# A change to a kernel

A Trainium2 kernel in Tile for eight cores. Each change is traced through the code before it is run; then its result is given, and at the end why.

## The inputs

From the reference program:

~~~python
kernel_name = 'mk_xattn_ffn_d1_seqx_r4_301bf4'
~~~

The reference program's inputs, by name, type and shape, before any split over the cores:

~~~text
x: bfloat16 [4, 512, 512]
ctx_1024: bfloat16 [4, 512, 256]
L0_xattn_Wq: bfloat16 [128, 256]
L0_xattn_bq: bfloat16 [128]
L0_xattn_Wk: bfloat16 [128, 256]
L0_xattn_bk: bfloat16 [128]
L0_ffn_gate_w: bfloat16 [512, 1536]
L0_ffn_up_w: bfloat16 [512, 1536]
L0_ffn_down_w: bfloat16 [1536, 512]
L0_ffn_gate_scale: bfloat16 [1536]
L0_ffn_up_scale: bfloat16 [1536]
L0_ffn_down_scale: bfloat16 [512]
~~~

## The kernel

This version passes the check below.

~~~python
from concourse import mybir
from concourse.libnrt import (
    TRN2_NUM_CORES_PER_NODE,
    PhysicalAddress,
    get_dma_mask_from_physical,
    logical_to_physical_core_id,
)
from concourse.masks import make_identity
BF = mybir.dt.bfloat16
F32 = mybir.dt.float32
U16 = mybir.dt.uint16
ALU = mybir.AluOpType
ACTF = mybir.ActivationFunctionType
AX = mybir.AxisListType
ET = mybir.EngineType
GROUPS = [list(range(8))]
NODE = TRN2_NUM_CORES_PER_NODE
PIECES = [(0, 0, 256), (0, 256, 256), (1, 0, 256), (1, 256, 128), (1, 384, 128)]
def route_to_rank0(arm):
    rank = arm.logical % 8
    phys0 = logical_to_physical_core_id(arm.logical - rank, arm.node_id_4, trn_type="TRN2")
    return rank, PhysicalAddress.from_phys(phys0), get_dma_mask_from_physical(arm.pa.phys, phys0)
def input_shard_spec():
    ab = ("core_a", "core_b")
    return {
        "x": (ab, "hbm", None),
        "ctx_1024": (ab, None, None),
        "L0_ffn_gate_w": (ab, "hbm"),
        "L0_ffn_up_w": (ab, "hbm"),
        "L0_ffn_down_w": (ab, "hbm"),
    }
def kernel(tc, ins, outs):
    nc = tc.nc
    out = outs[0]
    x_d, ctx_d = ins["x"], ins["ctx_1024"]
    gw_d, uw_d, dw_d = ins["L0_ffn_gate_w"], ins["L0_ffn_up_w"], ins["L0_ffn_down_w"]
    v, a, g, pe = nc.vector, nc.scalar, nc.gpsimd, nc.tensor
    with tc.sbuf_pool(name="sb", bufs=1) as sb, tc.psum_pool(name="ps", bufs=1) as ps, tc.manual_schedule(
        engines={ET.PE, ET.DVE, ET.Activation, ET.Pool, ET.SP}
    ):
        def S(shape, dt, name):
            return sb.tile(shape, dt, name=name)
        def P(shape, dt, tag, bufs):
            return ps.tile(shape, dt, tag=tag, bufs=bufs, name="ps_" + tag)
        ctx_sb = S([128, 4, 256], BF, "ctx_sb")
        wqk_sb = S([128, 2, 256], BF, "wqk_sb")
        bqk = S([1, 2, 128], BF, "bqk")
        ones = S([1, 1], BF, "ones")
        rows = S([24, 128], BF, "rows")
        x_sb = S([128, 2, 512], BF, "x_sb")
        gw = S([128, 768], BF, "gw")
        uw = S([128, 768], BF, "uw")
        dw = S([128, 3, 256], BF, "dw")
        dsc = S([128, 512], BF, "dsc")
        ident = S([128, 128], BF, "ident")
        mhalf = S([128, 1], F32, "mhalf")
        warm = S([128, 512], BF, "warm")
        order = [(0, 0), (1, 0), (0, 1), (1, 1), (0, 2), (1, 2), (2, 0), (2, 1), (2, 2)]
        mine = [[S([128, 256], BF, f"m{w}{c}") for c in range(3)] for w in range(3)]
        allw = [[S([128, 8, 256], BF, f"aw{w}{c}") for c in range(3)] for w in range(3)]
        oall = [S([128, 7, n], BF, f"oa{q}") for q, (_, _, n) in enumerate(PIECES)]
        ob = [S([128, n], BF, f"ob{q}") for q, (_, _, n) in enumerate(PIECES)]
        cc_cm = tc.collective(
            replica_groups=GROUPS,
            sems=9 + len(PIECES),
            shared_outs=[allw[w][c][:] for w, c in order] + [o[:] for o in oall],
        )
        cc = cc_cm.__enter__()
        inc = [0]
        def send(i, dst, src):
            inc[0] = cc.remote_dma_broadcast_einops(dst[:], src[:], remote_sem=cc.sems[i], repeat="R p f -> S p R f")
        def send_w(i):
            w, c = order[i]
            send(i, allw[w][c], mine[w][c])
        ctx_v = ctx_d[0].rearrange("(k p) c -> p k c", p=128)
        rowv = lambda name: ins[name].rearrange("(o d) -> o d", o=1)
        nc.sync.dma_start(out=ctx_sb[:, 0:2, :], in_=ctx_v[:, 0:2, :])
        nc.sync.dma_start(out=wqk_sb[:, 1, :], in_=ins["L0_xattn_Wk"][:, :])
        nc.sync.dma_start(out=ctx_sb[:, 2:4, :], in_=ctx_v[:, 2:4, :])
        nc.sync.dma_start(out=wqk_sb[:, 0, :], in_=ins["L0_xattn_Wq"][:, :])
        for j in range(2):
            nc.sync.dma_start(out=x_sb[:, j, :], in_=x_d[0, j * 128:(j + 1) * 128, :])
        nc.sync.dma_start(out=gw[:, 0:256], in_=gw_d[:, 0:256])
        nc.sync.dma_start(out=uw[:, 0:256], in_=uw_d[:, 0:256])
        nc.sync.dma_start(out=gw[:, 256:768], in_=gw_d[:, 256:768])
        nc.sync.dma_start(out=uw[:, 256:768], in_=uw_d[:, 256:768])
        nc.sync.dma_start(out=dw[:], in_=dw_d.rearrange("(k p) c -> p k c", p=128))
        v.memset(warm[:], 0.0)
        v.memset(ones[:], 1.0)
        g.dma_start(out=bqk[:, 1, :], in_=rowv("L0_xattn_bk"))
        make_identity(nc, ident[:])
        g.memset(mhalf[:], -0.5)
        g.dma_start(out=rows[0:12, :], in_=ins["L0_ffn_gate_scale"].rearrange("(o d) -> o d", d=128))
        g.dma_start(out=rows[12:24, :], in_=ins["L0_ffn_up_scale"].rearrange("(o d) -> o d", d=128))
        g.dma_start(
            out=dsc[:], in_=ins["L0_ffn_down_scale"].rearrange("(o d) -> o d", o=1).broadcast_to([128, 512])
        )
        edum = S([1, 1], F32, "edum")
        a.activation(out=edum[:], in_=warm[0:1, 0:1], func=ACTF.Exp)
        a.dma_start(out=bqk[:, 0, :], in_=rowv("L0_xattn_bq"))
        def warmup(n, cols=128, tag="x", bufs=4):
            wps = P([128, 512], F32, tag, bufs)
            for _ in range(n):
                pe.matmul(wps[:, 0:cols], lhsT=warm[:, 0:128], rhs=warm[:, 0:cols], start=True, stop=True)
        warmup(4, 512, "t", 2)
        ex = [S([128, 768], BF, f"ex{w}") for w in range(3)]
        wfull = (gw[:], uw[:], dw[:].rearrange("p k c -> p (k c)"))
        def quant_exp(w, c0, c1):
            cs = slice(c0 * 256, c1 * 256)
            v.tensor_scalar(out=ex[w][:, cs].bitcast(U16), in0=wfull[w][:, cs].bitcast(U16), scalar1=0x7F80, scalar2=None, op0=ALU.bitwise_and)
            v.tensor_scalar(out=ex[w][:, cs], in0=ex[w][:, cs], scalar1=2.0 ** -6, scalar2=24.0, op0=ALU.max, op1=ALU.mult)
        def quant_round(eng, w, c):
            t = sb.tile([128, 256], BF, tag="qt", bufs=3, name="qt")
            e = ex[w][:, c * 256:(c + 1) * 256]
            eng.tensor_tensor(out=t[:], in0=wfull[w][:, c * 256:(c + 1) * 256], in1=e, op=ALU.add)
            eng.tensor_tensor(out=mine[w][c][:], in0=t[:], in1=e, op=ALU.subtract)
        def stats_rstd(mv, name):
            rstd = S([128, 1], F32, name)
            v.tensor_scalar(out=mv[:, 1:2], in0=mv[:, 1:2], scalar1=1e-5, scalar2=None, op0=ALU.add)
            g.tensor_tensor(out=rstd[:], in0=mv[:, 1:2], in1=mhalf[:], op=ALU.pow)
            return rstd
        st1 = S([128, 2, 6], F32, "st1")
        mv1 = [S([128, 2], F32, f"mv1{j}") for j in range(2)]
        rst1 = []
        xn = S([128, 2, 512], BF, "xn")
        def ln1_stats(j):
            v.bn_stats(out=st1[:, j, :], in_=x_sb[:, j, :])
        def ln1_aggr(j):
            v.bn_aggr(out=mv1[j][:], in_=st1[:, j, :])
            rst1.append(stats_rstd(mv1[j], f"rstd1{j}"))
        ctxT = S([128, 2, 512], BF, "ctxT")
        wT = S([128, 2, 2, 128], BF, "wT")
        qkT = S([128, 2, 512], BF, "qkT")
        bqf = S([128, 2], F32, "bqf")
        copy = lambda eng: v.tensor_copy if eng == 0 else a.copy
        def ctx_T(h, eng):
            p = P([128, 2, 256], BF, "t", 2)
            for nk in range(2):
                for ck in range(2):
                    pe.transpose(p[:, ck, nk * 128:(nk + 1) * 128], ctx_sb[:, 2 * h + nk, ck * 128:(ck + 1) * 128], ident[:])
            copy(eng)(out=ctxT[:, :, h * 256:(h + 1) * 256], in_=p[:])
        def w_T(w, eng):
            p = P([128, 2, 128], BF, "a", 2)
            for ck in range(2):
                pe.transpose(p[:, ck, :], wqk_sb[:, w, ck * 128:(ck + 1) * 128], ident[:])
            copy(eng)(out=wT[:, w, :, :], in_=p[:])
        def proj(w, h):
            p = P([128, 256], F32, "x", 4)
            for ck in range(2):
                pe.matmul(p[:], lhsT=wT[:, w, ck, :], rhs=ctxT[:, ck, h * 256:(h + 1) * 256], start=ck == 0, stop=ck == 1)
            return p
        def proj_ev(p, w, h, eng):
            o = qkT[:, w, h * 256:(h + 1) * 256]
            if eng == 0:
                v.tensor_scalar(out=o, in0=p[:], scalar1=bqf[:, w:w + 1], scalar2=None, op0=ALU.add)
            else:
                a.activation(out=o, in_=p[:], func=ACTF.Identity, bias=bqf[:, w:w + 1])
        ctx_T(0, 0)
        w_T(1, 1)
        ctx_T(1, 0)
        w_T(0, 1)
        warmup(1, 256)
        bps = P([128, 2], F32, "t", 2)
        for w in (1, 0):
            pe.matmul(bps[:, w:w + 1], lhsT=bqk[:, w, :], rhs=ones[:], start=True, stop=True)
        v.tensor_copy(out=bqf[:], in_=bps[:])
        ln1_stats(0)
        ln1_stats(1)
        k0 = proj(1, 0)
        k1 = proj(1, 1)
        q0 = proj(0, 0)
        q1 = proj(0, 1)
        proj_ev(k0, 1, 0, 1)
        proj_ev(k1, 1, 1, 0)
        proj_ev(q0, 0, 0, 1)
        proj_ev(q1, 0, 1, 0)
        attnT = S([128, 4, 512], BF, "attnT")
        xnT = S([128, 4, 256], BF, "xnT")
        eng_e = {}
        e_s = {}
        def energy(mt):
            p = P([128, 512], F32, *(("a", 2) if mt < 2 else ("x", 4)))
            pe.matmul(p[:], lhsT=qkT[:, 0, mt * 128:(mt + 1) * 128], rhs=qkT[:, 1, :], start=True, stop=True)
            eng_e[mt] = p
        def rowmax(mt):
            nmax = S([128, 1], F32, f"nmax{mt}")
            v.tensor_reduce(out=nmax[:], in_=eng_e[mt][:], axis=AX.X, op=ALU.max, negate=True)
            e = S([128, 512], BF, f"e{mt}")
            ssum = S([128, 1], F32, f"ssum{mt}")
            a.activation(out=e[:], in_=eng_e[mt][:], func=ACTF.Exp, bias=nmax[:], accum_out=ssum[:])
            e_s[mt] = (e, ssum)
        rs_s = [S([128, 1], F32, f"rs{mt}") for mt in range(4)]
        def recip(mt):
            v.reciprocal(out=rs_s[mt][:], in_=e_s[mt][1][:])
        def norm(mt):
            e, ssum = e_s[mt]
            en = S([128, 512], BF, f"en{mt}")
            v.tensor_scalar(out=en[:], in0=e[:], scalar1=rs_s[mt][:], scalar2=None, op0=ALU.mult)
            p = P([128, 4, 128], BF, "a" if mt == 2 else "t", 2)
            for nk in range(4):
                pe.transpose(p[:, nk, :], en[:, nk * 128:(nk + 1) * 128], ident[:])
            return p
        def evac(mt, p, eng):
            copy(eng)(out=attnT[:, :, mt * 128:(mt + 1) * 128], in_=p[:])
        x2p = [[None, None], [None, None]]
        def residual(j, hh):
            x2p[j][hh] = P([128, 256], F32, "x", 4)
            pe.matmul(x2p[j][hh][:], lhsT=ident[:], rhs=x_sb[:, j, hh * 256:(hh + 1) * 256], start=True, stop=False)
        def xm(j, mt):
            for nk in range(4):
                pe.matmul(
                    x2p[j][mt // 2][:, (mt % 2) * 128:(mt % 2 + 1) * 128], lhsT=xnT[:, nk, j * 128:(j + 1) * 128],
                    rhs=attnT[:, nk, mt * 128:(mt + 1) * 128], start=False, stop=(mt % 2 == 1 and nk == 3),
                )
        xn = S([128, 2, 512], BF, "xn")
        def ln1_norm(j):
            v.tensor_scalar(out=xn[:, j, :], in0=x_sb[:, j, :], scalar1=mv1[j][:, 0:1], scalar2=rst1[j][:], op0=ALU.subtract, op1=ALU.mult)
        def xn_T(j):
            p = P([128, 4, 128], BF, "a", 2)
            for nk in range(4):
                pe.transpose(p[:, nk, :], xn[:, j, nk * 128:(nk + 1) * 128], ident[:])
            a.copy(out=xnT[:, :, j * 128:(j + 1) * 128], in_=p[:])
        st2 = S([128, 2, 2, 6], F32, "st2")
        mv2 = [S([128, 2], F32, f"mv2{j}") for j in range(2)]
        rst2 = [None, None]
        xc = S([128, 2, 512], BF, "xc")
        hs = [slice(0, 256), slice(256, 512)]
        dgl = [S([128, 128], BF, f"dgl{j}") for j in range(2)]
        xlT = S([128, 2, 4, 128], BF, "xlT")
        def ln2_stats(j, hh):
            v.bn_stats(out=st2[:, j, hh, :], in_=x2p[j][hh][:])
        def ln2_rstd(j):
            v.bn_aggr(out=mv2[j][:], in_=st2[:, j, :, :])
            rst2[j] = stats_rstd(mv2[j], f"rstd2{j}")
        def ln2_center(j, hh):
            a.activation(out=xc[:, j, hs[hh]], in_=x2p[j][hh][:], func=ACTF.Identity, bias=mv2[j][:, 0:1], scale=-1.0)
        def ln2_diag(j):
            v.tensor_scalar(out=dgl[j][:], in0=ident[:], scalar1=rst2[j][:], scalar2=-1.0, op0=ALU.mult, op1=ALU.mult)
        def ln2_T(j, eng0=0):
            for k2 in range(2):
                p = P([128, 2, 128], F32, ("t", "a")[k2], 2)
                for hk in range(2):
                    pe.matmul(p[:, hk, :], lhsT=xc[:, j, (2 * k2 + hk) * 128:(2 * k2 + hk + 1) * 128], rhs=dgl[j][:], start=True, stop=True)
                copy(k2 or eng0)(out=xlT[:, j, 2 * k2:2 * k2 + 2, :], in_=p[:])
        for mt in range(4):
            energy(mt)
        kp = P([128, 256], F32, "x", 4)
        def keep(n):
            for _ in range(n):
                pe.matmul(kp[:], lhsT=warm[:, 0:128], rhs=warm[:, 0:256], start=True, stop=True)
        keep(22)
        ln1_aggr(0)
        quant_exp(0, 0, 1)
        rowmax(0)
        rowmax(1)
        rowmax(2)
        recip(0)
        rowmax(3)
        quant_round(g, 0, 0)
        send_w(0)
        pt0 = norm(0)
        evac(0, pt0, 1)
        recip(1)
        ln1_norm(0)
        xn_T(0)
        pt1 = norm(1)
        evac(1, pt1, 1)
        recip(2)
        quant_exp(1, 0, 1)
        quant_round(g, 1, 0)
        send_w(1)
        pt2 = norm(2)
        recip(3)
        residual(0, 0)
        residual(0, 1)
        evac(2, pt2, 0)
        pt3 = norm(3)
        sdum = S([128, 1], F32, "sdum")
        a.activation(out=sdum[:], in_=mhalf[:], func=ACTF.Silu)
        xm(0, 0)
        xm(0, 1)
        ln1_aggr(1)
        evac(3, pt3, 0)
        xm(0, 2)
        xm(0, 3)
        quant_exp(0, 1, 2)
        ln2_stats(0, 0)
        quant_exp(1, 1, 2)
        ln2_stats(0, 1)
        ln2_rstd(0)
        ln2_center(0, 0)
        ln2_center(0, 1)
        sc = S([128, 24], F32, "sc")
        p = P([128, 24], BF, "t", 2)
        pe.transpose(p[:], rows[:], ident[:24, :24])
        keep(5)
        quant_round(v, 0, 1)
        send_w(2)
        v.tensor_copy(out=sc[:], in_=p[:])
        ln2_diag(0)
        ln2_T(0)
        quant_round(g, 1, 1)
        send_w(3)
        residual(1, 0)
        residual(1, 1)
        x2 = S([128, 2, 512], F32, "x2")
        fT = S([128, 2, 12, 128], BF, "fT")
        its = [it for c in range(3) for it in (2 * c, 2 * c + 1, 6 + 2 * c, 7 + 2 * c)]
        waited = set()
        def need(w, c):
            i = order.index((w, c))
            if i not in waited:
                waited.add(i)
                cc.wait_inc(cc.sems[i], inc[0], acquire=[allw[w][c][:]])
        def gate_up(j, it):
            half, c, o = it // 6, (it % 6) // 2, (it % 2) * 128
            need(0, c)
            need(1, c)
            pg = P([128, 128], F32, "a", 2)
            pu = P([128, 128], F32, "t", 2)
            for w, pp in ((0, pg), (1, pu)):
                for hk in range(4):
                    pe.matmul(pp[:], lhsT=allw[w][c][:, hk * 2 + half, o:o + 128], rhs=xlT[:, j, hk, :], start=hk == 0, stop=hk == 3)
            s = sb.tile([128, 128], BF, tag="s", bufs=3, name="s")
            a.activation(out=s[:], in_=pg[:], func=ACTF.Silu, scale=sc[:, it:it + 1])
            v.scalar_tensor_tensor(out=fT[:, j, it, :], in0=pu[:], scalar=sc[:, 12 + it:13 + it], in1=s[:], op0=ALU.mult, op1=ALU.mult)
        def keep_x2(j, hh):
            a.copy(out=x2[:, j, hs[hh]], in_=x2p[j][hh][:])
        def down(j, cols, tags):
            ps_ = [P([128, n], F32, tg, 4 if tg == "x" else 2) for (_, n), tg in zip(cols, tags)]
            for c in range(3):
                need(2, c)
                for (c0, n), p_ in zip(cols, ps_):
                    h, o = c0 // 256, c0 % 256
                    for gq in range(4):
                        pe.matmul(
                            p_[:], lhsT=fT[:, j, 3 * gq + c, :], rhs=allw[2][c][:, 2 * gq + h, o:o + n],
                            start=c == 0 and gq == 0, stop=c == 2 and gq == 3,
                        )
            return ps_
        def finish(q, p_):
            j, c0, n = PIECES[q]
            cs = slice(c0, c0 + n)
            t = sb.tile([128, n], F32, tag="ot", bufs=2, name="ot")
            v.tensor_tensor(out=t[:], in0=p_[:], in1=dsc[:, cs], op=ALU.mult)
            v.tensor_tensor(out=ob[q][:], in0=t[:], in1=x2[:, j, cs], op=ALU.add)
        def xm_second():
            for mt in range(4):
                xm(1, mt)
        side = {
            0: lambda: (quant_exp(0, 2, 3), quant_round(g, 0, 2), send_w(4), ln1_norm(1), xn_T(1)),
            1: lambda: (quant_exp(1, 2, 3),),
            2: lambda: (quant_round(v, 1, 2), send_w(5), xm_second()),
            3: lambda: (keep_x2(0, 0),),
            4: lambda: (ln2_stats(1, 0), ln2_stats(1, 1)),
            5: lambda: (ln2_rstd(1), ln2_center(1, 0), quant_exp(2, 0, 3)),
            6: lambda: (ln2_center(1, 1), quant_round(g, 2, 0), send_w(6)),
            7: lambda: (ln2_diag(1), quant_round(g, 2, 1), send_w(7)),
            8: lambda: (ln2_T(1, 1), quant_round(g, 2, 2), send_w(8)),
            9: lambda: keep_x2(0, 1),
            10: lambda: keep_x2(1, 0),
            11: lambda: keep_x2(1, 1),
        }
        for n, it in enumerate(its):
            gate_up(0, it)
            if n in side:
                side[n]()
        for it in its[:4]:
            gate_up(1, it)
        d0 = down(0, [(0, 256), (256, 256)], "xx")
        finish(0, d0[0])
        finish(1, d0[1])
        for it in its[4:]:
            gate_up(1, it)
        for q in range(2, len(PIECES)):
            (d,) = down(1, [PIECES[q][1:]], "x")
            finish(q, d)
        od = out.rearrange("b (s j p) c -> j p (b s) c", s=2, j=2)
        for arm in tc.SwitchCoreId([ET.Pool, ET.SP], n=512):
            rank, to, mask = route_to_rank0(arm)
            if rank:
                for q in range(len(PIECES)):
                    cc.remote_dma(
                        oall[q][:, rank - 1, :], ob[q][:], remote_sem=cc.sems[9 + q],
                        pid=to.pnc, routing_id=to.rid, dma_engine_mask=mask,
                    )
                continue
            arrivals = 0
            for r in range(1, 8):
                src = logical_to_physical_core_id(arm.logical + r, arm.node_id_4, trn_type="TRN2")
                arrivals += bin(get_dma_mask_from_physical(src, arm.pa.phys)).count("1")
            for q, (j, c0, n) in enumerate(PIECES):
                cc.wait_inc(cc.sems[9 + q], arrivals, acquire=[oall[q][:]])
                nc.sync.dma_start(out=od[j, :, 0, c0:c0 + n], in_=ob[q][:])
                nc.sync.dma_start(out=od[j, :, 1:8, c0:c0 + n], in_=oall[q][:])
        cc_cm.__exit__(None, None, None)
~~~

## The check

Each version is built for the chip and then run in the instruction-level simulator with its race detector on. The run must end, and the outputs must be finite and agree with the reference within bounds. A version can fail by a data race, a semaphore race, a deadlock, NaN or inf, wrong values, a read of memory that it has not written, or a refusal by the build. The simulator fills memory that was never written with NaN and refuses most reads of bytes that still belong to an earlier tile. Tile gives a tile its slot at its first write; tiles of one tag take their slots in the order in which the code first writes them, while other ready work may be reordered; a deadlock over slots is found when the kernel is built.

## Change 1, to the kernel above

~~~diff
--- before.py
+++ after.py
@@ -78,6 +78,7 @@
         nc.sync.dma_start(out=wqk_sb[:, 1, :], in_=ins["L0_xattn_Wk"][:, :])
         nc.sync.dma_start(out=ctx_sb[:, 2:4, :], in_=ctx_v[:, 2:4, :])
         nc.sync.dma_start(out=wqk_sb[:, 0, :], in_=ins["L0_xattn_Wq"][:, :])
+        nc.sync.dma_start(out=bqk[:, 0, :], in_=rowv("L0_xattn_bq"))
         for j in range(2):
             nc.sync.dma_start(out=x_sb[:, j, :], in_=x_d[0, j * 128:(j + 1) * 128, :])
         nc.sync.dma_start(out=gw[:, 0:256], in_=gw_d[:, 0:256])
@@ -87,8 +88,8 @@
         nc.sync.dma_start(out=dw[:], in_=dw_d.rearrange("(k p) c -> p k c", p=128))
         v.memset(warm[:], 0.0)
         v.memset(ones[:], 1.0)
+        make_identity(nc, ident[:])
         g.dma_start(out=bqk[:, 1, :], in_=rowv("L0_xattn_bk"))
-        make_identity(nc, ident[:])
         g.memset(mhalf[:], -0.5)
         g.dma_start(out=rows[0:12, :], in_=ins["L0_ffn_gate_scale"].rearrange("(o d) -> o d", d=128))
         g.dma_start(out=rows[12:24, :], in_=ins["L0_ffn_up_scale"].rearrange("(o d) -> o d", d=128))
@@ -97,7 +98,6 @@
         )
         edum = S([1, 1], F32, "edum")
         a.activation(out=edum[:], in_=warm[0:1, 0:1], func=ACTF.Exp)
-        a.dma_start(out=bqk[:, 0, :], in_=rowv("L0_xattn_bq"))
         def warmup(n, cols=128, tag="x", bufs=4):
             wps = P([128, 512], F32, tag, bufs)
             for _ in range(n):
@@ -125,9 +125,11 @@
         xn = S([128, 2, 512], BF, "xn")
         def ln1_stats(j):
             v.bn_stats(out=st1[:, j, :], in_=x_sb[:, j, :])
-        def ln1_aggr(j):
-            v.bn_aggr(out=mv1[j][:], in_=st1[:, j, :])
-            rst1.append(stats_rstd(mv1[j], f"rstd1{j}"))
+        def ln1_aggr():
+            for j in range(2):
+                v.bn_aggr(out=mv1[j][:], in_=st1[:, j, :])
+            for j in range(2):
+                rst1.append(stats_rstd(mv1[j], f"rstd1{j}"))
         ctxT = S([128, 2, 512], BF, "ctxT")
         wT = S([128, 2, 2, 128], BF, "wT")
         qkT = S([128, 2, 512], BF, "qkT")
@@ -249,15 +251,18 @@
             for _ in range(n):
                 pe.matmul(kp[:], lhsT=warm[:, 0:128], rhs=warm[:, 0:256], start=True, stop=True)
         keep(22)
-        ln1_aggr(0)
+        ln1_aggr()
         quant_exp(0, 0, 1)
         rowmax(0)
+        quant_exp(1, 0, 1)
         rowmax(1)
         rowmax(2)
+        quant_round(g, 0, 0)
+        send_w(0)
+        quant_round(g, 1, 0)
+        send_w(1)
         recip(0)
         rowmax(3)
-        quant_round(g, 0, 0)
-        send_w(0)
         pt0 = norm(0)
         evac(0, pt0, 1)
         recip(1)
@@ -266,26 +271,27 @@
         pt1 = norm(1)
         evac(1, pt1, 1)
         recip(2)
-        quant_exp(1, 0, 1)
-        quant_round(g, 1, 0)
-        send_w(1)
+        quant_exp(0, 1, 2)
+        quant_round(g, 0, 1)
+        send_w(2)
         pt2 = norm(2)
         recip(3)
         residual(0, 0)
         residual(0, 1)
+        keep(2)
+        pt3 = norm(3)
         evac(2, pt2, 0)
-        pt3 = norm(3)
         sdum = S([128, 1], F32, "sdum")
         a.activation(out=sdum[:], in_=mhalf[:], func=ACTF.Silu)
         xm(0, 0)
         xm(0, 1)
-        ln1_aggr(1)
+        quant_exp(1, 1, 2)
         evac(3, pt3, 0)
         xm(0, 2)
         xm(0, 3)
-        quant_exp(0, 1, 2)
+        quant_round(g, 1, 1)
+        send_w(3)
         ln2_stats(0, 0)
-        quant_exp(1, 1, 2)
         ln2_stats(0, 1)
         ln2_rstd(0)
         ln2_center(0, 0)
@@ -293,16 +299,19 @@
         sc = S([128, 24], F32, "sc")
         p = P([128, 24], BF, "t", 2)
         pe.transpose(p[:], rows[:], ident[:24, :24])
-        keep(5)
-        quant_round(v, 0, 1)
-        send_w(2)
-        v.tensor_copy(out=sc[:], in_=p[:])
+        residual(1, 0)
+        residual(1, 1)
+        ln1_norm(1)
+        xn_T(1)
+        quant_exp(0, 2, 3)
+        keep(2)
         ln2_diag(0)
         ln2_T(0)
-        quant_round(g, 1, 1)
-        send_w(3)
-        residual(1, 0)
-        residual(1, 1)
+        v.tensor_copy(out=sc[:], in_=p[:])
+        quant_round(g, 0, 2)
+        send_w(4)
+        xm(1, 0)
+        xm(1, 1)
         x2 = S([128, 2, 512], F32, "x2")
         fT = S([128, 2, 12, 128], BF, "fT")
         its = [it for c in range(3) for it in (2 * c, 2 * c + 1, 6 + 2 * c, 7 + 2 * c)]
@@ -344,19 +353,16 @@
             t = sb.tile([128, n], F32, tag="ot", bufs=2, name="ot")
             v.tensor_tensor(out=t[:], in0=p_[:], in1=dsc[:, cs], op=ALU.mult)
             v.tensor_tensor(out=ob[q][:], in0=t[:], in1=x2[:, j, cs], op=ALU.add)
-        def xm_second():
-            for mt in range(4):
-                xm(1, mt)
         side = {
-            0: lambda: (quant_exp(0, 2, 3), quant_round(g, 0, 2), send_w(4), ln1_norm(1), xn_T(1)),
-            1: lambda: (quant_exp(1, 2, 3),),
-            2: lambda: (quant_round(v, 1, 2), send_w(5), xm_second()),
-            3: lambda: (keep_x2(0, 0),),
-            4: lambda: (ln2_stats(1, 0), ln2_stats(1, 1)),
-            5: lambda: (ln2_rstd(1), ln2_center(1, 0), quant_exp(2, 0, 3)),
-            6: lambda: (ln2_center(1, 1), quant_round(g, 2, 0), send_w(6)),
-            7: lambda: (ln2_diag(1), quant_round(g, 2, 1), send_w(7)),
-            8: lambda: (ln2_T(1, 1), quant_round(g, 2, 2), send_w(8)),
+            0: lambda: (xm(1, 2), xm(1, 3), quant_exp(1, 2, 3), quant_round(g, 1, 2), send_w(5)),
+            1: lambda: ln2_stats(1, 0),
+            2: lambda: ln2_stats(1, 1),
+            3: lambda: (ln2_rstd(1), ln2_center(1, 0)),
+            4: lambda: (ln2_center(1, 1), quant_exp(2, 0, 1), quant_round(g, 2, 0), send_w(6)),
+            5: lambda: (quant_exp(2, 1, 2), quant_round(g, 2, 1), send_w(7)),
+            6: lambda: (ln2_diag(1), keep_x2(0, 0)),
+            7: lambda: (quant_exp(2, 2, 3), quant_round(g, 2, 2), send_w(8)),
+            8: lambda: ln2_T(1, 1),
             9: lambda: keep_x2(0, 1),
             10: lambda: keep_x2(1, 0),
             11: lambda: keep_x2(1, 1),
@@ -365,15 +371,14 @@
             gate_up(0, it)
             if n in side:
                 side[n]()
-        for it in its[:4]:
+        for it in its[:8]:
             gate_up(1, it)
-        d0 = down(0, [(0, 256), (256, 256)], "xx")
-        finish(0, d0[0])
-        finish(1, d0[1])
-        for it in its[4:]:
+        (d,) = down(0, [PIECES[0][1:]], "x")
+        finish(0, d)
+        for it in its[8:]:
             gate_up(1, it)
-        for q in range(2, len(PIECES)):
-            (d,) = down(1, [PIECES[q][1:]], "x")
+        for q in range(1, len(PIECES)):
+            (d,) = down(PIECES[q][0], [PIECES[q][1:]], "x")
             finish(q, d)
         od = out.rearrange("b (s j p) c -> j p (b s) c", s=2, j=2)
         for arm in tc.SwitchCoreId([ET.Pool, ET.SP], n=512):
~~~

### Trace

1. The hunks in order.
 - Loads: `bqk[:, 0, :]` moves from the ACT queue to SP; `make_identity` moves ahead of the `bqk[:, 1, :]` load on Pool.
 - `ln1_aggr()` now handles both j; it touches `st1`, `mv1`, `rst1`.
 - First softmax hunk: `quant_exp(1, 0, 1)`, the rounds of (0,0) and (1,0), and sends 0 and 1 move up.
 - Second: round (0,1) moves to Pool with send 2; `keep(2)` is added after `residual(0, 1)`; `pt3 = norm(3)` goes before `evac(2, ...)`.
 - Also in the second: `quant_exp(1, 1, 2)`, round (1,1) and send 3 move up.
 - Third: `keep(5)` goes; `residual(1, 0)`, `residual(1, 1)`, `ln1_norm(1)`, `xn_T(1)` and `keep(2)` stand before `ln2_T(0)`; the copy into `sc` comes after it; then send 4, `xm(1, 0)`, `xm(1, 1)`. PSUM tags x, a, t.
 - `side` is rewritten; `xm_second` is gone.
 - Tail: eight second-half `gate_up` calls, then single-piece `down` calls on tag x.

2. Loads. The two `bqk` writes cover different rows of the middle dimension, so they are disjoint. Both precede the `bps` matmuls in code, and `ident` is made before the first transpose. Tile tracks these dependencies, whichever queue issues the load.

3. `ln1_aggr()`. `ln1_stats(0)` and `ln1_stats(1)` fill both `st1` rows earlier. `rst1.append` runs for j = 0 then 1, so `rst1[j]` is the right tile for `ln1_norm(0)` and `ln1_norm(1)`.

4. Quantised sends. Does every round read an exponent already made? (0,0): `quant_exp(0, 0, 1)`. (1,0): `quant_exp(1, 0, 1)` before `rowmax(1)`. (0,1), (1,1), (0,2) and (1,2) each follow their own call, and w = 2 is now built chunk by chunk in side 4, 5 and 7. The sends run 0,1,2,3 in the prelude, 4 before the loop, 5 in side 0, then 6, 7, 8. `order[i]` gives (0,0),(1,0),(0,1),(1,1),(0,2),(1,2),(2,0),(2,1),(2,2), matching the `mine` tile rounded just before each. All are Pool operations between SBUF tiles, which that engine can reach.

5. Waits. `need(0, 0)` and `need(1, 0)` come at n = 0, chunk 1 first at n = 4, chunk 2 first at n = 8. Send 5 comes at n = 0, so each send precedes its wait in code. `need(2, c)` is first met in the first `down`, after send 8 at n = 7. Semaphore indices do not change.

6. Tag t (2 slots). pt0 and pt1 are read by `evac(0)` and `evac(1)`; pt3 then takes one slot and is read by `evac(3)`. The `rows` transpose tile stays live across `ln2_T(0)`, whose k2 = 0 tile needs the other slot, pt3's, already evacuated. The `sc` copy follows on DVE and waits only for that earlier transpose. Two live tiles, two slots: it fits.

7. Tag a (2 slots). Energies 0 and 1 are read by `rowmax(0)` and `rowmax(1)`, then xn_T(0), pt2, xn_T(1) and `ln2_T(0)`'s k2 = 1 tile follow. pt2 is read by `evac(2, pt2, 0)`, now after norm(3)'s multiply on DVE; that multiply needs only `e3` and `recip(3)`. No cycle.

8. Tag x (4 slots), in first-write order: warm-up, k0, k1, q0, q1, energy 2, energy 3, kp, x2p[0][0], x2p[0][1], x2p[1][0], x2p[1][1]. The first seven are read by `proj_ev` and `rowmax` before the last residuals, apart from the warm-up tile, which nothing reads. At `residual(1, 1)` the live candidates are x2p[0][0], x2p[0][1], x2p[1][0] and kp. Can any of the four be released?

9. kp: the `keep` loop writes `kp[:]`, one closure tile, not a fresh one per call. Its last use was `keep(5)`, before both residuals, so kp's slot was free for the twelfth tile. Now the last `keep(2)` follows `quant_exp(0, 2, 3)`, after `residual(1, 1)`. A tile's release depends on all its accessors, so kp is held until that later PE instruction.

10. x2p[0][0]: its last reader is `keep_x2(0, 0)`, now in side 6, behind `gate_up` ACT work needing `xlT` from `ln2_T(0)`, whose matmuls also come after `residual(1, 1)` on PE. x2p[0][1] is last read in side 9. x2p[1][0] still awaits `xm(1, 0)`, its stats and side 10. None can be released first.

11. Could the two `keep` matmuls overtake `residual(1, 1)`? They depend only on `warm` and the already placed kp, so a free scheduler could. The kernel opens `tc.manual_schedule` with `ET.PE` among its engines, which reads as keeping PE in code order; the body of that call is not printed. Under that reading PE stops at `residual(1, 1)`, waiting for a slot freed only by a PE instruction behind it: five tiles, four slots. The earlier `keep(2)`, before x2p[1][0], is harmless.

12. The rest. `residual` uses `start=True` on each x2p tile once, and all `xm` calls accumulate after it; the skill's PSUM page says `first_mm` clears only its own bank, and the tiles use different banks. `ln2_stats(1, 0)` at side 1 follows `xm(1, 3)`. In the tail, `PIECES[0][1:]` is (0, 256), `fT[:, 0]` is complete after the first loop, and `range(1, 5)` covers the other four pieces with their own j. Values and shapes hold.

13. Weighing: the only fault is the slot cycle of steps 8 to 11, with kp kept alive past the fifth concurrent claim on a four-slot tag. With PE held in code order it is met on every schedule and found at build time as a deadlock. The remaining doubt is whether the scheduler may hoist `keep(2)`. The forecast is a deadlock.

Verdict before the run: it deadlocks (chance of passing: 17 in 100).

### Result

The version deadlocked.

~~~text
concourse.bass_interp.DeadlockException: Deadlock detected!
Tile ps_x_408 (needed by I-409, InstMatmult from kernel.py::210) is waiting for a slot of tag 'x' of pool 'ps' (bufs=4); all of that tag's slots are held by ps_x_253, ps_x_356, ps_x_358, ps_x_406.
If the tiles on a line above must be live at the same time, raise bufs= for their tag or give some of them another tag.
Core 0, ins I-412, InstMatmult from kernel.py::223 deadlocked waiting for instruction I-409, InstMatmult from kernel.py::210 to start in instruction I-412
Core 0, ins I-413, InstMatmult from kernel.py::223 deadlocked waiting for instruction I-412, InstMatmult from kernel.py::223 to start in instruction I-413
Core 0, ins I-414, InstMatmult from kernel.py::223 deadlocked waiting for instruction I-413, InstMatmult from kernel.py::223 to start in instruction I-414
Core 0, ins I-416, InstTensorCopy from kernel.py::224 deadlocked waiting for instruction I-414, InstMatmult from kernel.py::223 to complete in instruction I-416
Core 0, ins I-416, InstTensorCopy from kernel.py::224 deadlocked waiting for instruction I-413, InstMatmult from kernel.py::223 to complete in instruction I-416
Core 0, ins I-416, InstTensorCopy from kernel.py::224 deadlocked waiting for instruction I-415, InstMatmult from concourse/ker
~~~

## Trying a fix

Step 9 found it. `ps_x_408` is x2p[1][1]; holders `ps_x_253`, `ps_x_356`, `ps_x_358` and `ps_x_406` are kp, x2p[0][0], x2p[0][1] and x2p[1][0]. The second `keep(2)` must precede `residual(1, 0)`, so kp frees its slot before the fourth x2p tile needs one.

~~~diff
--- before.py
+++ after.py
@@ -300,4 +300,5 @@
         p = P([128, 24], BF, "t", 2)
         pe.transpose(p[:], rows[:], ident[:24, :24])
+        keep(2)
         residual(1, 0)
         residual(1, 1)
@@ -305,5 +306,4 @@
         xn_T(1)
         quant_exp(0, 2, 3)
-        keep(2)
         ln2_diag(0)
         ln2_T(0)
~~~

The last kp matmul now precedes both second-half residuals, so `residual(1, 1)` can take kp's slot and the four x2p tiles fill tag x. Tags a and t keep their first-write order, and their earlier tiles have readers ahead of each reuse. The first `down` tile waits for `keep_x2(0, 0)`, which precedes it. No value changes. A race hidden by the deadlock is the remaining risk, and it looks small. Chance of passing: 91 in 100.

The patched version passed the check.

The patched version passed, though not run on a chip. This confirms that four slots suffice and that the deadlock hid no second fault that the check reports. The patch cures the fault, keeping both matmuls; it gives up their place behind `xn_T(1)`. "must precede `residual(1, 0)`" is too strict: a place between `residual(1, 0)` and `residual(1, 1)` also leaves four claims on four slots. That place was not run. The try's sentence on readers in tags a and t has one exception: nothing reads the warm-up tile of tag `t`, and its slot is free after its own matmuls.

## Why change 1 failed

The deciding rule is Tile's: a slot is released only after all accessors of its tile. The code supplies the four slots of tag `x` and the single tile `kp` that every `keep` call writes. In the passing kernel `keep(5)` stood before both second-half residuals, so `kp`'s slot was free when `x2p[1][1]` was first written.

On a chip. The build stops while the instructions are being ordered, so no program exists and nothing reaches a chip.

The trace in hindsight. The forecast was right, by the real cause. Steps 8 to 11 decided it: they follow `kp` as one closure tile, count five claims on four slots, and show that no other `x2p` tile can be released first. The counts, twelve first writes on `x` up to `x2p[1][1]` and the last reads at `side` 6, 9 and 10, recompute correctly.

Step 11 rested on a reading of `tc.manual_schedule`, whose body is not printed, and said so. The message settles that doubt and the one in step 13: the later PE instructions in its printed part each wait for the one before to start, and `kp` still holds its slot, so its last matmuls did not overtake the held residual. The failing version never reached the values, sends and waits of steps 4, 5 and 12; the patched version has those lines unchanged and passed.

To carry over. When dummy matmuls reusing one long-lived PSUM tile are moved, find that tile's last use again and count the live tiles of its tag at every first write that now comes before it on an engine kept in code order.
